# A change to a kernel

A Trainium2 kernel in raw Bass. Each change is traced through the code before it is run; then its result is given, and at the end why.

## The inputs

From the reference program:

~~~python
kernel_name = 'mk_gnn_preln_d4_gnn_r32_6caad2'
~~~

The reference program's inputs, by name, type and shape:

~~~text
x: float32 [50000, 128]
src: int32 [50000]
dst: int32 [50000]
edge_attr_64: float32 [50000, 64]
edge_attr_8: float32 [50000, 8]
edge_type_8: int32 [50000]
edge_weight: float32 [50000]
L0_gnn_ln1_g: float32 [128]
L0_gnn_ln1_b: float32 [128]
L0_gnn_W1: float32 [8, 128, 128]
L0_gnn_root1: float32 [128, 128]
L0_gnn_b1: float32 [128]
L0_gnn_ln2_g: float32 [128]
L0_gnn_ln2_b: float32 [128]
L0_gnn_W2: float32 [8, 128, 128]
L0_gnn_root2: float32 [128, 128]
L0_gnn_b2: float32 [128]
L1_gnn_Wq: float32 [128, 128]
L1_gnn_bq: float32 [128]
L1_gnn_Wk: float32 [128, 128]
L1_gnn_bk: float32 [128]
L1_gnn_Wv: float32 [128, 128]
L1_gnn_bv: float32 [128]
L1_gnn_Wo: float32 [128, 128]
L1_gnn_bo: float32 [128]
L1_gnn_edge_bias: float32 [8, 8]
L1_gnn_W1: float32 [128, 128]
L1_gnn_b1: float32 [128]
L1_gnn_W2: float32 [128, 128]
L1_gnn_b2: float32 [128]
L1_gnn_g1: float32 [128]
L1_gnn_be1: float32 [128]
L1_gnn_g2: float32 [128]
L1_gnn_be2: float32 [128]
L2_gnn_W_msg1: float32 [128, 192]
L2_gnn_Wih1: float32 [384, 128]
L2_gnn_Whh1: float32 [384, 128]
L2_gnn_bih1: float32 [384]
L2_gnn_bhh1: float32 [384]
L2_gnn_W_msg2: float32 [128, 192]
L2_gnn_Wih2: float32 [384, 128]
L2_gnn_Whh2: float32 [384, 128]
L2_gnn_bih2: float32 [384]
L2_gnn_bhh2: float32 [384]
L3_gnn_W0: float32 [128, 128]
L3_gnn_gru_w_ih: float32 [384, 128]
L3_gnn_gru_w_hh: float32 [384, 128]
L3_gnn_gru_b_ih: float32 [384]
L3_gnn_gru_b_hh: float32 [384]
L3_gnn_lin_w: float32 [128, 128]
L3_gnn_lin_b: float32 [128]
~~~

## The kernel

This version passes the check below. Parts that the changes do not touch are left out, as marked.

~~~python
from contextlib import ExitStack
import concourse.bass as bass
from concourse import mybir
P = 128
D = 128
RELATIONS = 8
HEADS = 8
HEAD_DIM = D // HEADS
EDGE_DIM = 64
B = 4
SLOTS = 4
EPS = 1e-5
# ... lines 13 to 23 left out
class At:
    def __init__(self, turn, slot):
        self.turn, self.s = turn, slot
        self.b = turn * SLOTS + slot
    def back(self, k):
        s = (self.s - k) % SLOTS
        return At(self.turn + (self.s - k - s) // SLOTS, s)
    def has(self, k):
        return not isinstance(self.turn, int) or self.b >= k
# ... lines 33 to 37 left out
    def did(self, step):
        assert self.steps[self.at_step % len(self.steps)] == step, (step, self.at_step)
        self.at_step += 1
        return self.sem, 1
    def after(self, at, step):
        return self.sem, at.b * len(self.steps) + (self.steps.index(step) + 1)
class Moves:
    def __init__(self, nc, name, n):
        self.sems, self.n = [nc.alloc_semaphore(f"{name}{s}") for s in range(SLOTS)], n
    def did(self, at):
        return self.sems[at.s], 16
    def after(self, at):
        return self.sems[at.s], (at.turn + 1) * (16 * self.n)
# ... lines 51 to 53 left out
def batches(eng, turns, *stages):
    lags = max(lag for _, lag in stages)
    peeled = 2 if lags <= SLOTS else 3
    def each(at):
        for stage, lag in stages:
            if at.has(lag) and not (isinstance(at.turn, int) and at.b - lag >= SLOTS * turns):
                stage(at.back(lag))
    for b in range(peeled * SLOTS):
        each(At(b // SLOTS, b % SLOTS))
    with eng.Fori(peeled, turns) as turn:
        for slot in range(SLOTS):
            each(At(turn, slot))
    for b in range(SLOTS * turns, SLOTS * turns + lags):
        each(At(b // SLOTS, b % SLOTS))
# ... lines 68 to 98 left out
        self.T, self.turns = T, T // (SLOTS * B)
# ... lines 100 to 108 left out
        self.before = sb("before", [P, P])
# ... lines 110 to 121 left out
def sort_edges(nc, g, src, dst, edge_type, edge_weight, edge_attr_8, edge_attr_64, records, embedding):
    T = g.T
    with Pass(nc, "sort") as w:
# ... lines 125 to 134 left out
        free = [w.sb(f"free{k}", [P, T]) for k in range(2)]
# ... lines 136 to 178 left out
        def one_hots(dve, digit_ready, steps, pe_used):
            def stage(at):
                dve.wait_ge(*digit_ready.after(at, "digit"))
                if at.has(SLOTS):
                    dve.wait_ge(*pe_used(at.back(SLOTS)))
                for j in range(B):
                    dve.tensor_scalar(one_hi[at.s][:, j, :], iota[:, 0:P], digit[at.s][:, j, 0:1], None, ALU.is_equal)
                    last = dve.tensor_scalar(one_lo[at.s][:, j, :], iota[:, 0:T], digit[at.s][:, j, 1:2], None,
                                             ALU.is_equal)
                last.then_inc(*steps.did("one_hots"))
            return stage
        act_c = w.steps("act_c", "digit")
        dve_c = w.steps("dve_c", "one_hots")
        pe_c = w.steps("pe_c", "counted")
        zeroed, scanned, offset = w.sem("zeroed"), w.sem("scanned"), w.sem("offset")
        with nc.Block() as block:
            @block.scalar
            def _(act):
                def stage(at):
                    if at.has(SLOTS):
                        act.wait_ge(*dve_c.after(at.back(SLOTS), "one_hots"))
# ... lines 200 to 202 left out
            def _(dve):
                batches(dve, g.turns, (one_hots(dve, act_c, dve_c, lambda at: pe_c.after(at, "counted")), 0))
# ... lines 205 to 214 left out
                dve.scalar_tensor_tensor(free[0][:, :], dst_f[:, :], 1.0, count[:, :], ALU.add, ALU.subtract).then_inc(scanned, 1)
# ... lines 216 to 222 left out
            def _(pe):
                pe.matmul(total[:, :], zeros16[:, 0:P], zeros16[:, 0:T], start=True, stop=False,
                          skip_group_check=True).then_inc(zeroed, 1)
                def stage(at):
                    pe.wait_ge(*dve_c.after(at, "one_hots"))
                    for j in range(B):
                        last = pe.matmul(total[:, :], one_hi[at.s][:, j, :], one_lo[at.s][:, j, :],
                                         start=False, stop=False, skip_group_check=True)
                    last.then_inc(*pe_c.did("counted"))
                batches(pe, g.turns, (stage, 0))
                pe.matmul(total[:, :], zeros16[:, 0:P], zeros16[:, 0:T], start=False, stop=True,
                          skip_group_check=True).then_inc(zeroed, 1)
                pe.wait_ge(scanned, 3)
                pe.matmul(total[:, 0:1], g.before[:, :], upto[:, T - 1:T], start=True, stop=True).then_inc(offset, 1)
        hi_t, hi_t16 = w.slots("hi_t", [P, B, P]), w.slots("hi_t16", [P, B, P], F16)
        pairs16 = w.slots("pairs16", [P, B, P], F16)
        row = w.slots("row", [P, B, RECORD])
        place, place_i = w.slots("place", [P, B]), w.slots("place_i", [P, B], I32)
        junk = w.sb("junk", [P, T])
        hi_ps = w.ps("hi_ps", [P, B, P], F16)
        same_ps = w.ps("same_ps", [P, B, P])
        more_ps = [w.ps(f"more_ps{k}", [P, T]) for k in range(2)]
        at_ps = [w.ps(f"at_ps{k}", [P, T]) for k in range(2)]
        act_d, act_r, act_t = w.steps("act_d", "digit"), w.steps("act_r", "row"), w.steps("act_t", "hi_t16", "hi_t")
        dve_a = w.steps("dve_a", "one_hots")
        dve_p = w.steps("dve_p", "pairs")
        dve_f = w.steps("dve_f", *[f"free{j}" for j in range(B)])
        dve_r = w.steps("dve_r", *[f"place{j}" for j in range(B)], "place_i")
        pe_t, pe_s = w.steps("pe_t", "hi_ps"), w.steps("pe_s", "same_ps")
        pe_r = w.steps("pe_r", *[f"{x}{j}" for j in range(B) for x in ("more", "at")])
        got, stored = w.moves("got", 1), w.moves("stored", B)
        gate = w.sem("gate")
        embed = Embed(w, g, *embedding)
        with nc.Block() as block:
            @block.sync
            def _(sp):
                embed.affine.load(sp)
                def load(at):
                    if at.has(SLOTS):
                        sp.wait_ge(*stored.after(at.back(SLOTS)))
                    sp.dma_start(row[at.s][:, :, FIELDS:RECORD],
                                 columns_of(edge_attr_64, T)[:, at.columns(), :]).then_inc(*got.did(at))
                batches(sp, g.turns, *embed.stages(sp, embed.sp), (load, 1))
                for stores in embed.stores:
                    stores.all_of(sp, g.turns)
            @block.scalar
            def _(act):
                def copy_digit(at):
                    if at.has(SLOTS):
                        act.wait_ge(*dve_a.after(at.back(SLOTS), "one_hots"))
                    act.copy(digit[at.s][:, :, :], digits[:, at.columns(), :]).then_inc(*act_d.did("digit"))
                def copy_hi(at):
                    act.wait_ge(*pe_t.after(at, "hi_ps"))
                    if at.has(SLOTS):
                        act.wait_ge(*pe_r.after(at.back(SLOTS), f"at{B - 1}"))
                    act.copy(hi_t16[at.s][:, :, :], hi_ps[:, :, :]).then_inc(*act_t.did("hi_t16"))
                    act.copy(hi_t[at.s][:, :, :], hi_ps[:, :, :]).then_inc(*act_t.did("hi_t"))
                def copy_row(at):
                    if at.has(SLOTS):
                        act.wait_ge(*stored.after(at.back(SLOTS)))
                    act.copy(row[at.s][:, :, 0:FIELDS], g.record[:, at.columns(), :]).then_inc(*act_r.did("row"))
                batches(act, g.turns, (copy_digit, 0), (copy_hi, 1), (copy_row, 2), *embed.stages(act, embed.act))
            @block.vector
            def _(dve):
                def pairs(at):
                    dve.wait_ge(*pe_s.after(at, "same_ps"))
                    if at.has(SLOTS):
                        dve.wait_ge(*pe_r.after(at.back(SLOTS), f"at{B - 1}"))
                    dve.tensor_tensor(pairs16[at.s][:, :, :], same_ps[:, :, :],
                                      g.before[:, :].unsqueeze(1).to_broadcast([P, B, P]),
                                      ALU.mult).then_inc(*dve_p.did("pairs"))
                def find(at, j):
                    dve.wait_ge(*pe_r.after(at, f"at{j}"))
                    if j:
                        dve.wait_ge(*dve_r.after(at, f"place{j - 1}"))
                    dve.tensor_tensor_reduce(out=junk[:, :], in0=at_ps[j % 2][:, :], in1=one_lo[at.s][:, j, :],
                                             scale=1.0, scalar=0.0, op0=ALU.mult, op1=ALU.add,
                                             accum_out=place[at.s][:, j:j + 1]).then_inc(*dve_r.did(f"place{j}"))
                    if j == B - 1:
                        if at.has(SLOTS):
# ... lines 303 to 328 stand in the diff
                def turn(at):
                    pe.wait_ge(*dve_a.after(at, "one_hots"))
                    if at.has(1):
                        pe.wait_ge(*act_t.after(at.back(1), "hi_t"))
                    for j in range(B):
                        last = pe.transpose(hi_ps[:, j, :], one_hi[at.s][:, j, :], ident16[:, :])
                    last.then_inc(*pe_t.did("hi_ps"))
                def same(at):
                    pe.wait_ge(*act_t.after(at, "hi_t16"))
                    if at.has(1):
                        pe.wait_ge(*dve_p.after(at.back(1), "pairs"))
                    for j in range(B):
                        last = pe.matmul(same_ps[:, j, :], hi_t16[at.s][:, j, :], hi_t16[at.s][:, j, :],
                                         start=True, stop=True)
                    last.then_inc(*pe_s.did("same_ps"))
                def lookup(at):
                    pe.wait_ge(*act_t.after(at, "hi_t"))
                    pe.wait_ge(*dve_p.after(at, "pairs"))
                    for j in range(B):
                        if j >= 2:
                            pe.wait_ge(*dve_f.after(at, f"free{j - 2}"))
                        elif at.has(1):
                            pe.wait_ge(*dve_f.after(at.back(1), f"free{j + B - 2}"))
                        pe.matmul(more_ps[j % 2][:, :], one_hi[at.s][:, j, :], one_lo[at.s][:, j, :],
                                  start=True, stop=True).then_inc(*pe_r.did(f"more{j}"))
                        if j:
                            pe.wait_ge(*dve_f.after(at, f"free{j - 1}"))
                        elif at.has(1):
                            pe.wait_ge(*dve_f.after(at.back(1), f"free{B - 1}"))
                        if j >= 2:
                            pe.wait_ge(*dve_r.after(at, f"place{j - 2}"))
                        elif at.has(1):
                            pe.wait_ge(*dve_r.after(at.back(1), f"place{j + B - 2}"))
# ... lines 362 to 368 stand in the diff
                    pool.wait_ge(*act_r.after(at, "row"))
                    pool.wait_ge(*got.after(at))
                    pool.wait_ge(*dve_r.after(at, "place_i"))
                    pool.sem_inc(gate, 1)
                    for j in range(B):
                        pool.indirect_dma_start(
                            out=records[:, :], out_offset=bass.IndirectOffsetOnAxis(ap=place_i[at.s][:, j:j + 1], axis=0),
                            in_=row[at.s][:, j, :], in_offset=None).then_inc(*stored.did(at))
                batches(pool, g.turns, *embed.stages(pool, embed.pool), (scatter, 3))
                stored.all_of(pool, g.turns)
def read_order(nc, g, records):
    T = g.T
    with Pass(nc, "order") as w:
        loaded, chain, ready, spread = (w.sem(n) for n in ("loaded", "chain", "ready", "spread"))
        spare, other = w.sb("spare", [P, T]), w.sb("other", [P, T])
        place_i = w.sb("place_i", [P, 1], I32)
        place = w.sb("place", [P, 1])
        number = w.sb("number", [P, 1])
        diag = [w.sb(f"diag{k}", [P, P]) for k in range(2)]
        mask = w.sb("mask", [P, P])
        after = w.sb("after", [P, P])
        first_ps, last_ps = w.ps("first_ps", [P, P]), w.ps("last_ps", [P, P])
        with nc.Block() as block:
            @block.sync
            def _(sp):
                sp.dma_start(g.record[:, :, :], columns_of(records, T)[:, :, 0:FIELDS]).then_inc(loaded, 16)
            @block.gpsimd
            def _(pool):
                pool.iota(place_i[:, :], pattern=[[1, 1]], base=-1, channel_multiplier=T).then_inc(ready, 1)
                pool.affine_select(out=after[:, :], in_=g.ones[:, :], pattern=[[-1, P]], compare_op=ALU.is_gt,
                                   fill=0.0, base=0, channel_multiplier=1).then_inc(ready, 1)
            @block.tensor
            def _(pe):
                pe.wait_ge(spread, 1)
                pe.matmul(first_ps[:, :], g.ones[:, :], diag[0][:, :], start=True, stop=True)
                pe.matmul(last_ps[:, :], g.ones[:, :], diag[1][:, :], start=True, stop=True).then_inc(spread, 1)
            @block.vector
            def _(dve):
                n = 0
                def then(ins):
                    nonlocal n
                    n += 1
                    ins.then_inc(chain, 1)
                    dve.wait_ge(chain, n)
                dve.wait_ge(loaded, 16)
                dve.wait_ge(ready, 2)
                target = g.record[:, :, DST]
                first, last = g.record[:, 0, DST:DST + 1], g.record[:, T - 1, DST:DST + 1]
                then(dve.tensor_copy(g.src[:, :], g.record[:, :, SRC]))
                then(dve.tensor_copy(g.dst[:, :], target))
                then(dve.memset(g.record[:, 0, SAME:SAME + 1], 0.0))
                then(dve.tensor_tensor(g.record[:, 1:T, SAME], g.record[:, 1:T, DST], g.record[:, 0:T - 1, DST],
                                       ALU.is_equal))
                then(dve.tensor_scalar(g.far_flag[:, :], g.record[:, :, SAME], 1.0, FAR, ALU.subtract, ALU.mult))
                then(dve.tensor_copy(g.far_flag_back[:, 0:T - 1], g.far_flag[:, 1:T]))
                then(dve.memset(g.far_flag_back[:, T - 1:T], -FAR))
                then(dve.tensor_scalar(spare[:, :], target, first, None, ALU.is_equal))
                then(dve.tensor_scalar(other[:, :], target, last, None, ALU.is_equal))
                then(dve.tensor_reduce(number[:, :], spare[:, :], AX.X, ALU.add))
                then(dve.tensor_scalar(g.in_first[:, :], spare[:, :], 1.0, FAR, ALU.subtract, ALU.mult))
                then(dve.tensor_scalar(g.in_last[:, :], other[:, :], 1.0, FAR, ALU.subtract, ALU.mult))
                then(dve.tensor_copy(place[:, :], place_i[:, :]))
                then(dve.tensor_tensor(g.first_end[:, :], place[:, :], number[:, :], ALU.add))
                then(dve.tensor_scalar(diag[0][:, :], g.ident[:, :], first, None, ALU.mult))
                dve.tensor_scalar(diag[1][:, :], g.ident[:, :], last, None, ALU.mult).then_inc(spread, 1)
                dve.wait_ge(spread, 2)
                then(dve.scalar_tensor_tensor(g.carries[:, :], first_ps[:, :], last, g.before[:, :],
                                              ALU.is_equal, ALU.mult))
                then(dve.scalar_tensor_tensor(mask[:, :], last_ps[:, :], first, after[:, :], ALU.is_equal, ALU.mult))
                then(dve.tensor_scalar(g.far_before[:, :], mask[:, :], 1.0, FAR, ALU.subtract, ALU.mult))
                then(dve.scalar_tensor_tensor(mask[:, :], first_ps[:, :], last, g.before[:, :], ALU.is_equal, ALU.mult))
                then(dve.tensor_scalar(g.far_after[:, :], mask[:, :], 1.0, FAR, ALU.subtract, ALU.mult))
def gatherer(pool, w, g, gate, gathered, free_after, *sources):
    copied = w.steps("numbers", *[f"numbers{k}" for k in range(len(sources))])
    numbers = [w.slots(f"numbers{k}_", [P, B], I32) for k in range(len(sources))]
    def stage(at):
        if at.has(SLOTS):
            pool.wait_ge(*gathered.after(at.back(SLOTS)))
            for wait in free_after(at.back(SLOTS)):
                pool.wait_ge(*wait)
# ... lines 449 to 511 left out
def relational_sums(nc, name, g, table, weights, sums_table):
    T = g.T
    groups = ((2, 5), (5, RELATIONS))
    with Pass(nc, name) as w:
# ... lines 516 to 538 left out
        with nc.Block() as block:
# ... lines 540 to 558 left out
            def _(pe):
                def turn(at):
# ... lines 561 to 566 left out
                def products(at):
                    pe.wait_ge(loaded, 16)
                    pe.wait_ge(*act_t.after(at, "rows_t"))
                    for c in (0, 2):
# ... lines 571 to 576 left out
                        for h, (a, b) in enumerate(groups):
# ... lines 578 to 580 left out
                            elif at.has(1):
# ... lines 582 to 586 left out
                batches(pe, g.turns, (turn, 0), (products, 1))
# ... lines 588 to 744 left out
        forth, back = w.sb("forth", [P, T]), w.sb("back", [P, T])
# ... lines 746 to 799 left out
class Norm:
    def __init__(self, w, name, factors=None):
        self.factors = factors
        self.stats = w.slots(f"{name}_stats", [P, B, 6])
        self.moments = w.slots(f"{name}_moments", [P, B, 2])
        self.variance = w.slots(f"{name}_variance", [P, B])
        self.scale = w.slots(f"{name}_scale", [P, B])
        self.shift = w.slots(f"{name}_shift", [P, B])
        self.minus_half = w.sb(f"{name}_minus_half", [P, B])
        self.gate, self.set = w.sem(f"{name}_gate"), w.sem(f"{name}_set")
        self.measured = w.steps(f"{name}_measured", "stats", "moments", "variance")
        self.rooted = w.steps(f"{name}_rooted", "scale")
        self.shifted = w.steps(f"{name}_shifted", *(["shift"] if factors is None else ["factor", "shift"]))
# ... lines 813 to 818 left out
    def aggregate(self, dve, at):
        dve.wait_ge(*self.measured.after(at, "stats"))
        dve.sem_inc(self.gate, 1)
        for j in range(B):
            last = dve.bn_aggr(self.moments[at.s][:, j, :], self.stats[at.s][:, j, :])
        last.then_inc(*self.measured.did("moments"))
    def add_eps(self, dve, at):
        dve.wait_ge(*self.measured.after(at, "moments"))
        if at.has(SLOTS):
            dve.wait_ge(*self.rooted.after(at.back(SLOTS), "scale"))
        dve.tensor_scalar(self.variance[at.s][:, :], self.moments[at.s][:, :, 1], EPS, None,
# ... lines 830 to 842 left out
    def make_shift(self, dve, at, shift_used):
# ... lines 844 to 850 left out
        dve.scalar_tensor_tensor(self.shift[at.s][:, :], self.moments[at.s][:, :, 0], -1.0, self.scale[at.s][:, :],
                                 ALU.mult, ALU.mult).then_inc(*self.shifted.did("shift"))
    def relu(self, act, at, out, rows):
        act.wait_ge(*self.shifted.after(at, "shift"))
        for j in range(B):
            last = act.activation(out[:, j, :], rows[:, j, :], ACT.Relu, bias=self.shift[at.s][:, j:j + 1],
                                  scale=self.scale[at.s][:, j:j + 1])
        return last
class Affine:
# ... lines 860 to 868 left out
    def scale(self, act, at, out, rows):
        act.wait_ge(*self.norm.shifted.after(at, "shift"))
        for j in range(B):
            last = act.activation(out[:, j, :], rows[:, j, :], ACT.Identity, bias=self.norm.shift[at.s][:, j:j + 1],
# ... lines 873 to 923 left out
class Embed:
    def __init__(self, w, g, x, gain, offset, x_plus_h, table):
# ... lines 926 to 944 left out
        def moments(dve, at):
            dve.wait_ge(*got.after(at))
            first.take_moments(dve, at, rows[at.s])
        def shift(dve, at):
# ... lines 949 to 956 left out
        def shift_again(dve, at):
            second.make_shift(dve, at, lambda a: affine.scaled.after(a, "scaled"))
        def apply(dve, at):
# ... lines 960 to 978 left out
        self.dve = (apply, 4), (shift_again, 3), (shift, 1), (add, 2), (moments, 0)
        self.act = (gelu, 4), (relu, 1), (scale, 3)
        self.pool = (root_again, 2), (root, 0)
    def stages(self, eng, which):
        return [(lambda at, stage=stage: stage(eng, at), lag) for stage, lag in which]
def between(nc, g, sums_table, table, root, bias, gain, offset, out_table):
    T = g.T
    with Pass(nc, "between") as w:
# ... lines 987 to 996 left out
        pe_r = w.steps("pe_r", "root_ps")
        act_t, act_o = w.steps("act_t", "rows_t"), w.steps("act_o", "out")
        dve_c = w.steps("dve", "conv")
        with nc.Block() as block:
# ... lines 1001 to 1021 left out
            def _(pe):
                def turn(at):
# ... lines 1024 to 1027 left out
                def product(at):
# ... lines 1029 to 1033 left out
                    rows_times(pe, root_ps[at.s % 2], rows_t[at.s], weight[:, :], added).then_inc(*pe_r.did("root_ps"))
                batches(pe, g.turns, (turn, 0), (product, 1))
            @block.scalar
            def _(act):
                def copy(at):
                    act.wait_ge(*pe_s.after(at, "t_ps"))
                    if at.has(SLOTS):
                        act.wait_ge(*pe_r.after(at.back(SLOTS), "root_ps"))
# ... lines 1042 to 1051 left out
            def _(dve):
# ... lines 1053 to 1055 left out
                def add(at):
                    dve.wait_ge(*pe_r.after(at, "root_ps"))
# ... lines 1058 to 1064 left out
                def shift(at):
                    norm.make_shift(dve, at, lambda a: affine.scaled.after(a, "scaled"))
                def apply(at):
                    affine.apply_gain(dve, at, inner[at.s])
                    affine.apply_offset(dve, at, inner[at.s])
                batches(dve, g.turns, (apply, 5), (shift, 4), (add, 1))
def project(nc, g, sums_table, table, root, bias, x_plus_h, w_qkv, b_qkv, x_table, h_table, q_table, kv_table):
    T = g.T
    with Pass(nc, "project") as w:
# ... lines 1074 to 1085 left out
        pe_t, pe_r, pe_h = w.steps("pe_t", "t_ps"), w.steps("pe_r", "root_ps"), w.steps("pe_h", "h_ps")
# ... lines 1087 to 1090 left out
        with nc.Block() as block:
# ... lines 1092 to 1124 left out
            def _(pe):
                def turn(at):
# ... lines 1127 to 1130 left out
                def product(at):
# ... lines 1132 to 1136 left out
                    rows_times(pe, root_ps[at.s % 2], rows_t[at.s], weight[:, :], added).then_inc(*pe_r.did("root_ps"))
# ... lines 1138 to 1149 left out
                batches(pe, g.turns, (turn, 0), (product, 1), (turn_h, 5), (heads, 6))
            @block.scalar
            def _(act):
                def copy(at):
                    act.wait_ge(*pe_t.after(at, "t_ps"))
                    if at.has(SLOTS):
                        act.wait_ge(*pe_r.after(at.back(SLOTS), "root_ps"))
# ... lines 1157 to 1169 left out
            def _(dve):
# ... lines 1171 to 1173 left out
                def add(at):
                    dve.wait_ge(*pe_r.after(at, "root_ps"))
# ... lines 1176 to 1187 left out
                def shift(at):
# ... lines 1189 to 1196 left out
                batches(dve, g.turns, (evacuate, 7), (shift, 4), (add, 1))
# ... lines 1198 to 1390 left out
def gated_unit(nc, name, g, sums_table, width, edge_sums, h_table, w_msg_t, w_ih_t, w_hh_t, b_ih, b_hh, out_table,
# ... lines 1392 to 1394 left out
    with Pass(nc, name) as w:
# ... lines 1396 to 1423 left out
        with nc.Block() as block:
# ... lines 1425 to 1465 left out
            def _(pool):
                free = lambda at: [pe_t.after(at, "e_ps")] + ([stored_e.after(at)] if first else [])
                gather = gatherer(pool, w, g, gate, gathered, free, (sums_table, g.end, sums, 0, width))
# ... lines 1469 to 1474 left out
            def _(pe):
                def turn(at):
# ... lines 1477 to 1520 left out
                batches(pe, g.turns, (turn, 0), (message, 1), (gates, 2))
# ... lines 1522 to 1554 left out
            def _(dve):
# ... lines 1556 to 1598 left out
                def shift(at):
# ... lines 1600 to 1602 left out
                else:
                    batches(dve, g.turns, (copy, 0), (shift, 6), (mix, 4), (add_x, 4), (gated, 2))
# ... lines 1605 to 1664 left out
def finish(nc, g, sums_table, rows_table, x_table, weight, inverse_root, lin_w_t, lin_b, out):
    T = g.T
    with Pass(nc, "finish") as w:
# ... lines 1668 to 1678 left out
        with nc.Block() as block:
# ... lines 1680 to 1701 left out
            def _(pe):
                def turn(at):
# ... lines 1704 to 1721 left out
                batches(pe, g.turns, (times_lin, 2), (times_weight, 1), (turn, 0))
# ... lines 1723 to 1759 left out
def graph_layers(nc, a, T, out):
    rows = P * T
    def table(name, width, more=0):
        return nc.dram_tensor(name, (rows + more, width), F32, kind="Internal").ap()
# ... lines 1764 to 1831 left out
~~~

## The check

Each version is built for the chip and then run in the instruction-level simulator with its race detector on. The run must end, and the outputs must be finite and agree with the reference within bounds. A version can fail by a data race, a semaphore race, a deadlock, NaN or inf, wrong values, a read of memory that it has not written, or a refusal by the build. The simulator fills memory that was never written with NaN and refuses most reads of bytes that still belong to an earlier tile.

## Change 1, to the kernel above

~~~diff
--- before.py
+++ after.py
@@ -303,26 +303,28 @@
                             dve.wait_ge(*stored.after(at.back(SLOTS)))
                         dve.wait_ge(*dve_r.after(at, f"place{B - 1}"))
                         dve.tensor_copy(place_i[at.s][:, :], place[at.s][:, :]).then_inc(*dve_r.did("place_i"))
-                def places(at):
-                    for j in range(B):
-                        dve.wait_ge(*pe_r.after(at, f"more{j}"))
-                        if j:
-                            dve.wait_ge(*dve_f.after(at, f"free{j - 1}"))
-                            dve.wait_ge(*pe_r.after(at, f"at{j - 1}"))
-                        elif at.has(1):
-                            dve.wait_ge(*dve_f.after(at.back(1), f"free{B - 1}"))
-                            dve.wait_ge(*pe_r.after(at.back(1), f"at{B - 1}"))
-                        dve.tensor_tensor(free[(j + 1) % 2][:, :], more_ps[j % 2][:, :], free[j % 2][:, :],
-                                          ALU.add).then_inc(*dve_f.did(f"free{j}"))
-                        if j:
-                            find(at, j - 1)
-                        elif at.has(1):
-                            find(at.back(1), B - 1)
+                def column(at, j):
+                    dve.wait_ge(*pe_r.after(at, f"more{j}"))
+                    if j:
+                        dve.wait_ge(*dve_f.after(at, f"free{j - 1}"))
+                        dve.wait_ge(*pe_r.after(at, f"at{j - 1}"))
+                    elif at.has(1):
+                        dve.wait_ge(*dve_f.after(at.back(1), f"free{B - 1}"))
+                        dve.wait_ge(*pe_r.after(at.back(1), f"at{B - 1}"))
+                    dve.tensor_tensor(free[(j + 1) % 2][:, :], more_ps[j % 2][:, :], free[j % 2][:, :],
+                                      ALU.add).then_inc(*dve_f.did(f"free{j}"))
+                    if j:
+                        find(at, j - 1)
+                    elif at.has(1):
+                        find(at.back(1), B - 1)
                 for norm in embed.norms:
                     norm.prepare(dve)
                 dve.wait_ge(embed.affine.loaded, 2 * 16)
-                batches(dve, g.turns, (one_hots(dve, act_d, dve_a, lambda at: dve_r.after(at, f"place{B - 1}")), 0),
-                        *embed.stages(dve, embed.dve), (pairs, 1), (places, 2))
+                apply, shift_again, shift, add, moments = embed.stages(dve, embed.dve)
+                columns = [(lambda at, j=j: column(at, j), 2) for j in range(B)]
+                batches(dve, g.turns, columns[0],
+                        (one_hots(dve, act_d, dve_a, lambda at: dve_r.after(at, f"place{B - 1}")), 0),
+                        shift_again, shift, columns[1], apply, columns[2], add, columns[3], moments, (pairs, 1))
                 find(At(g.turns - 1, SLOTS - 1), B - 1)
             @block.tensor
             def _(pe):
@@ -362,7 +364,7 @@
                         pe.matmul(at_ps[j % 2][:, :], hi_t[at.s][:, j, :], free[j % 2][:, :], start=True, stop=False)
                         pe.matmul(at_ps[j % 2][:, :], pairs16[at.s][:, j, :], one_lo[at.s][:, j, :],
                                   start=False, stop=True).then_inc(*pe_r.did(f"at{j}"))
-                batches(pe, g.turns, (turn, 0), (same, 1), (lookup, 2))
+                batches(pe, g.turns, (same, 1), (lookup, 2), (turn, 0))
             @block.gpsimd
             def _(pool):
                 def scatter(at):
~~~

### Trace

1. The hunks in order.
 - DVE block of `sort_edges`: `places` (a loop over `j`) becomes `column(at, j)` with the same body. It touches `free[0..1]`, `more_ps`, `at_ps`, `junk`, `place`, `place_i`, and the semaphores `dve_f`, `dve_r`, `pe_r`.
 - DVE `batches` call: the order was one_hots(0), apply(4), shift_again(3), shift(1), add(2), moments(0), pairs(1), places(2). It is now column0(2), one_hots(0), shift_again(3), shift(1), column1(2), apply(4), column2(2), add(2), column3(2), moments(0), pairs(1).
 - PE `batches` call: turn(0), same(1), lookup(2) becomes same(1), lookup(2), turn(0). It touches `hi_ps`, `same_ps`, `more_ps`, `at_ps`.

2. Python and bookkeeping. `embed.stages` returns a list built from `self.dve = (apply, 4), (shift_again, 3), (shift, 1), (add, 2), (moments, 0)`, so the five-name unpacking matches in order and lag. `lambda at, j=j: column(at, j)` binds `j` early, and `stage(at.back(lag))` passes one argument. The largest DVE lag stays 4, so `peeled` is 2 as before, and PE's stays 2.

3. Do the build-time assertions in `did` still see the declared order? `dve_f` gets free0, free1, free2, free3 from columns 0 to 3 of one batch. `dve_r`: column1 gives place0, column2 place1, column3 place2, and the next batch's column0 gives place3 then place_i. That is the declared sequence, and the closing `find(At(g.turns - 1, SLOTS - 1), B - 1)` ends the last batch. `pe_t`, `pe_s` and `pe_r` are separate counters with one stage each. The two norms have separate counters, and the embed stages keep their order except for apply, which moved past the two shifts. The `did` calls inside apply are on left-out lines; its lag partners use the norms' `shifted`, while apply acts on the affine step. No assertion visible here trips.

4. First trips. b=0: DVE does one_hots(0) and moments(0); PE does turn(0), needing one_hots(0). b=1: PE starts with same(0), which waits for hi_t16(0); ACT's `copy_hi(0)` follows turn(0), already done. Then turn(1) waits for one_hots(1) and hi_t(0). DVE does one_hots(1), shift(0), moments(1), pairs(0); pairs(0) needs same(0). b=2: PE does same(1), needing pairs(0) and hi_t16(1), then lookup(0). DVE begins with column0(0), needing more0(0). There is no cycle.

5. Middle tick b: does column0 in front of one_hots block PE? column0(b-2) waits for more0(b-2), in lookup of tick b. With PE's former order, turn(b) would precede it and wait for one_hots(b), which sits behind column0. The PE hunk puts turn last, so this must be checked the other way: lookup(b-2) needs hi_t(b-2) from ACT tick b-1, pairs(b-2) from the end of DVE tick b-1, and same(b-1) ahead of it needs hi_t16(b-1). That copy is in ACT tick b, behind `copy_digit(b)`, which waits for one_hots(b-4). All of these are earlier work. It closes.

6. The interleave inside lookup(b-2), run by hand.
 - more0 waits free2(b-3); at0 waits free3(b-3), place2(b-3): all from DVE tick b-1.
 - column0 waits more0, free3(b-3), at3(b-3), gives free0, then `find(at.back(1), B - 1)` gives place3(b-3) and place_i(b-3).
 - at1 waits free0 and place3(b-3); both exist. column1 waits more1, free0, at0; gives free1, place0.
 - at2 waits free1, place0. column2 gives free2, place1. at3 waits free2, place1. column3 gives free3, place2.
 PE then reaches turn(b), whose one_hots(b) was issued after column0. The exchange is acyclic.

7. Stages between columns: can one stall against PE, ACT or Pool? shift_again(b-3) needs root_again(b-3), Pool tick b-1, fed by add(b-3) of DVE tick b-1. shift(b-1) needs root(b-1), Pool tick b-1, fed by moments(b-1). Pool's earlier scatter(b-5) needs place_i(b-5), from DVE tick b-2. apply(b-4) needs ACT `scale` of b-4, ACT tick b-1, which needs shift_again(b-4) of DVE tick b-1. add(b-2) needs relu(b-2), ACT tick b-1. ACT's tick b-1 in turn holds gelu(b-5), waiting on apply(b-5), behind column1(b-3), behind lookup(b-3); that needs `copy_hi(b-2)`, which ACT issues before gelu. moments(b) still follows apply(b-4), so a load reusing that slot has not lost an ordering it might have depended on.

8. Are accesses newly unordered? The writer of `free[(j + 1) % 2]` still waits for at{j-1}, the reader of its old contents, and for its own previous addition. `junk`: find(at,0) lacks a place wait, but find(at-1,3) is followed by `dve.wait_ge(*dve_r.after(at, f"place{B - 1}"))`, so the earlier write has completed. `one_lo`/`one_hi` of slot b mod 4: one_hots(b) waits for place3(b-4), which came after at3(b-4), the last PE reader. The in-order completion of matmuls that the Trainium skill's TensorE page states covers the earlier transposes of turn(b-4). The find's own read completed with place3.

9. PSUM after the PE reorder. turn(b) still waits for hi_t(b-1), the second ACT reader of `hi_ps`; same(b-1) still waits for pairs(b-2), the reader of `same_ps`; `more_ps` and `at_ps` keep their free and place waits. The Trainium skill's PSUM page makes a shared bank and quadrant the hazard; every reuse here has a completion wait. No tensor changes its size or bank.

10. apply moving behind shift_again(b-3) and shift(b-1): could ACT now write a buffer apply still uses? The released ACT work is scale(b-3) and relu(b-1), on slots of b-3 and b-1; apply works on slot b-4, distinct modulo 4 from both. The same-slot predecessors b-7 and b-5 had apply in earlier ticks either way. Embed's buffers are partly left out, so this rests on the four-slot form seen elsewhere.

11. Last trips, N batches. Tick N+1: column0..3(N-1), where column0 gives place_i(N-2) for scatter(N-2). Tick N+2: shift_again(N-1). Tick N+3: apply(N-1). After the loop the final find gives place3 and place_i(N-1), releasing scatter(N-1), which no DVE stage waits on. The Pool order root_again(N-1), scatter(N-2), scatter(N-1) is satisfied.

12. Weighing. The riskiest new arrangement is column0's wait for more0(b-2) ahead of one_hots(b); `(same, 1), (lookup, 2), (turn, 0)` closes it. Data hazards retain every wait of the old loop. The remaining doubt lies in the left-out Embed lines. The forecast is a pass.

Verdict before the run: it passes the check (chance of passing: 89 in 100).

### Result

The version passed the check.

## Why change 1 passed

A near version deadlocked:

~~~text
DeadlockException: Deadlock detected!
simulate(): machine quiescent with 28 timeline(s) still parked — deadlock:
  core 0 I-1129: parked on SemWait { wait: SyncWait { sync_type: semaphore, id: 119, ant_name: Some("sort_pe_r"), wait_mode: sem_ge_imm, wait_value: Some(1), wait_reg: None }, receive_overhead_ns: 7 }
  core 0 I-2318: parked on SemWait { wait: SyncWait { sync_type: semaphore, id: 113, ant_name: Some("sort_dve_a"), wait_mode: sem_ge_imm, wait_value: Some(3), wait_reg: None }, receive_overhead_ns: 12 }
[cut]
~~~

From that version to this one:

~~~diff
--- before.py
+++ after.py
@@ -365,5 +365,5 @@
                         pe.matmul(at_ps[j % 2][:, :], pairs16[at.s][:, j, :], one_lo[at.s][:, j, :],
                                   start=False, stop=True).then_inc(*pe_r.did(f"at{j}"))
-                batches(pe, g.turns, (turn, 0), (same, 1), (lookup, 2))
+                batches(pe, g.turns, (same, 1), (lookup, 2), (turn, 0))
             @block.gpsimd
             def _(pool):
~~~

The risky place is `column(at, 0)`. It now stands ahead of `one_hots` on the Vector queue and begins with `dve.wait_ge(*pe_r.after(at, f"more{j}"))`. `more0` comes from `lookup`, lag 2, on the tensor queue, and `turn` on that queue waits for `one_hots` of the current tick.

The near version kept `(turn, 0), (same, 1), (lookup, 2)`. At tick 2, Vector's `column` for batch 0 waits for `pe_r` ≥ 0·8 + 1 = 1, matching I-1129. The tensor queue's `turn` for batch 2 waits for `dve_a` ≥ 2·1 + 1 = 3, matching I-2318. The `one_hots` that would supply that 3 stands behind `column`, and the `lookup` that would supply the 1 stands behind `turn`: a cycle. ACT's `copy_digit` also waits on `sort_dve_a`, but reaches 3 only at batch 6, and `relu` for batch 1 blocks ACT before that, since it needs `shift`, which stands behind `column`.

With `(same, 1), (lookup, 2), (turn, 0)`, `more0` of batch 0 is issued before the wait for 3. `same` and `lookup` need only work from earlier ticks, columns already interleaved with them and, for `same`, ACT's `copy_hi` of the current tick, which itself waits only for work of earlier ticks.

In the kernel before the change `places` stood last, after `one_hots`, so `turn` first was safe. The rule comes from the code: each queue's waits stand in program order. No chip run is shown.

The trace in hindsight. The forecast was right. Step 5 decided it: it asked whether column0 ahead of `one_hots` blocks the tensor queue, and named the former order's trap, turn(b) waiting for one_hots(b) "which sits behind column0"; the near version deadlocked on exactly that pair. Step 6's waits, recounted, agree with the code. Steps 3, 7 and 10 rested partly on left-out Embed lines: what apply increments, what gelu and add wait for, and which buffers apply reads. For this build and the simulated run, the pass settles the doubt about them; it says nothing further about a chip.

To carry over. When a change moves a waiting stage ahead of a producing one on one engine's in-order queue, check the partner queue's stage order at the first tick where both stages run. The awaited increment must not stand behind a wait for what the moved stage now holds back.
